# A change to a kernel

A Trainium2 kernel in raw Bass. Each change is traced through the code before it is run; then its result is given, and at the end why.

## The inputs

From the reference program:

~~~python
kernel_name = 'mk_adaln_attn_ffn_d1_seqx_r8_3fd736'
~~~

The reference program's inputs, by name, type and shape:

~~~text
x: float32 [4, 256, 256]
cond_2048: float32 [4, 256]
L0_cond_W_ih: float32 [256, 768]
L0_cond_W_hh: float32 [256, 768]
L0_cond_b_ih: float32 [768]
L0_cond_b_hh: float32 [768]
L0_attn_Wq: float32 [256, 2048]
L0_attn_bq: float32 [2048]
L0_attn_Wk: float32 [256, 2048]
L0_attn_bk: float32 [2048]
L0_attn_Wv: float32 [256, 2048]
L0_attn_bv: float32 [2048]
L0_attn_Wo: float32 [2048, 256]
L0_attn_bo: float32 [256]
L0_cond2_W_emb: float32 [256, 512]
L0_cond2_b_emb: float32 [512]
L0_cond2_g_norm: float32 [256]
L0_cond2_W_qkv: float32 [256, 768]
L0_cond2_g_q: float32 [16]
L0_cond2_g_k: float32 [16]
L0_cond2_W_out: float32 [256, 256]
L0_ffn_gate_w: float32 [16, 256]
L0_ffn_expert_gate_up: float32 [16, 352, 256]
L0_ffn_expert_down: float32 [16, 256, 176]
L0_ffn_shared_gate_up: float32 [1408, 256]
L0_ffn_shared_down: float32 [256, 704]
L0_ffn_shared_gate_vec: float32 [1, 256]
~~~

## The kernel

This version passes the check below. Parts that the changes do not touch are left out, as marked.

~~~python
from contextlib import ExitStack
import numpy as np
import concourse.bass as bass
from concourse import mybir
# ... lines 5 to 11 stand in the diff
B, T, D = 4, 256, 256
J = D // P
NT = B * T
TILES = NT // P
HALF = 512
H2, DH2 = 16, 16
TC = T // P
E, TOPK, INTER, SHARED = 16, 4, 176, 704
HID = E * INTER + SHARED
NCH = -(-HID // P)
# ... lines 22 to 29 stand in the diff
    def inc(self, instruction, by=1):
        instruction.then_inc(self.sem, by)
        self.n += by
        return self.n
def cut(place, shapes):
    views, start = [], 0
    for shape in shapes:
        n = int(np.prod(shape[1:]))
        view = place[:, start:start + n]
        views.append(view.rearrange("p (a n) -> p a n", a=shape[1]) if len(shape) == 3 else view)
        start += n
    return views
def ahead(nc, stack, tag, shapes, sems, place=None):
    tensors = cut(place, shapes.values()) if place is not None else [
        stack.enter_context(nc.sbuf_tensor(f"{n}_{tag}", s, F32)) for n, s in shapes.items()]
    held = dict(zip(shapes, tensors))
    for name in sems:
# ... lines 47 to 290 stand in the diff
        "wo": [P, 2, D + 1]},
        ("const_in", "x_in", "wkv_in0", "wkv_in1", "wo_in0", "wo_in1"))
def attention_loads(sp, dram, a, x1):
    for dst, name in ((a["mask"], "mask"), (a["ident"], "ident"), (a["bo"], "bo")):
        sp.dma_start(dst[:], dram[name]).then_inc(a["const_in"], 16)
    sp.dma_start(a["wkv"][:, 0], dram["wkv"][0]).then_inc(a["wkv_in0"], 16)
    sp.dma_start(a["wo"][:, 0], dram["wo"][0]).then_inc(a["wo_in0"], 16)
    sp.dma_start(a["wkv"][:, 1], dram["wkv"][1]).then_inc(a["wkv_in1"], 16)
    sp.dma_start(x1[:], dram["xr"]).then_inc(a["x_in"], 16)
def attention_block(nc, dram, held, wq, gruT, QT, x1, load_ahead):
    scale = float(DH1) ** -0.5
    units = H1 * B
    with ExitStack() as ctx:
        def sb(name, shape, dt=F32):
            return ctx.enter_context(nc.sbuf_tensor(name, shape, dt))
        def sem(name):
            return ctx.enter_context(nc.semaphore(name))
        mask, ident, bo, wkv, wo = held["mask"], held["ident"], held["bo"], held["wkv"], held["wo"]
        qh = sb("qh", [P, 2, B, T])
        kh = sb("kh", [P, 2, B, T])
        vh = sb("vh", [P, 2, B, TC * DH1])
        logits = sb("logits", [P, 2, 3 * P])
        probs = sb("probs", [P, 2, 3 * P])
        probsT = sb("probsT", [P, 3 * P])
        g_hi = sb("g_hi", [P, J, B, T], F32R)
        g_lo = sb("g_lo", [P, J, B, T], F32R)
        wk_hi = sb("wk_hi", [P, 2, J * P], F32R)
        wk_lo = sb("wk_lo", [P, 2, J * P], F32R)
        wo_hi = sb("wo_hi", [P, 2, D], F32R)
        wo_lo = sb("wo_lo", [P, 2, D], F32R)
        oT_hi = sb("oT_hi", [P, T], F32R)
        oT_lo = sb("oT_lo", [P, T], F32R)
        zeros = sb("zeros", [P, D])
        waiter_p = sb("waiter_p", [1, 1])
        ones = sb("ones", [1, P])
        waiter = sb("waiter", [P, 1])
        waiter_o = sb("waiter_o", [P, 1])
        rmax = sb("rmax", [P, 2, TC])
        nmax = sb("nmax", [P, 2, TC])
# ... lines 330 to 332 left out
        S = [ctx.enter_context(nc.psum_tensor(f"S{i}", [P, HALF], F32)) for i in range(2)]
# ... lines 334 to 337 left out
        q_psum, q_read = sem("q_psum_a"), sem("q_read_a")
        ones_ready, zeros_ready, g_hi_ready, g_lo_ready = (sem(n) for n in (
            "ones_ready", "zeros_ready_a", "g_hi_ready", "g_lo_ready"))
        wk_hi_written, wk_split, wo_hi_written, wo_split = (sem(n) for n in (
            "wk_hi_written", "wk_split", "wo_hi_written", "wo_split"))
        qh_ready, s_psum, k_psum, v_psum, t_psum, o_psum, op_done = (sem(n) for n in (
            "qh_ready", "s_psum", "k_psum", "v_psum", "t_psum", "o_psum", "op_done"))
        k_ready, v_ready, pT_ready, oT_hi_ready, oT_ready = (sem(n) for n in (
            "k_ready", "v_ready", "pT_ready", "oT_hi_ready", "oT_ready"))
        max_ready, nmax_ready, exp_done, rinv_ready, p_ready, x1_ready = (sem(n) for n in (
# ... lines 348 to 357 left out
        def _(sp):
            sp.wait_ge(q_read, H1 + 1)
# ... lines 360 to 374 left out
        def _(pe):
# ... lines 376 to 380 left out
            def k_unit_parts(par, b, bank):
                n = 0
                for j in range(J):
                    cols = slice(j * P, (j + 1) * P)
# ... lines 385 to 409 left out
            def left_query(n):
                place, c = H1 + (n > 0), (n - 1) % H1
                if n >= B:
                    pe.wait_ge(q_read, n - B + 1)
# ... lines 414 to 418 left out
                mm.then_inc(q_psum, 1)
# ... lines 420 to 433 left out
            pe.wait_ge(q_read, H1 + 1)
# ... lines 435 to 443 left out
            def head(i, h, par, last):
                for b in range(B):
# ... lines 446 to 475 left out
                    pe.matmul(OB[:, P:T], vh[:, par, b, DH1:2 * DH1], probsT[:, 2 * P:3 * P],
                              start=False, stop=True, skip_group_check=True).then_inc(o_psum, 1)
# ... lines 478 to 483 left out
        def _(act):
            def key(par, b, bank, n):
                act.wait_ge(k_psum, n + 1)
                nc.scalar.activation(kh[:, par, b, :], bank[:, 0:T], ACT.Identity,
                                     bias=wkv[:, par, 2 * J * P:2 * J * P + 1]).then_inc(k_ready, 1)
            def exps(n, par):
                act.wait_ge(nmax_ready, n + 1)
                for tc in range(TC):
                    c = slice(tc * P, (2 * tc + 1) * P)
                    a = nc.scalar.activation(probs[:, par, c], logits[:, par, c], ACT.Exp,
                                             bias=nmax[:, par, tc:tc + 1],
                                             accum_out=rsum[:, par, tc:tc + 1])
                a.then_inc(exp_done, 1)
            for b in range(B):
                nc.scalar.activation(g_hi[:, :, b, :], gruT[:, :, b, LEADING:],
                                     ACT.Copy).then_inc(g_hi_ready, 1)
            for b in range(B):
                key(0, b, (OB, S[1])[b % 2], b)
                for n in left_after[b]:
                    place, c = H1 + (n > 0), (n - 1) % H1
                    act.wait_ge(q_psum, n + 1)
                    nc.scalar.activation(QT[:, place, :, :, c],
                                         acc[n % B][:, 0:B * QB].rearrange("p (b t) -> p b t", b=B),
                                         ACT.Identity,
                                         bias=wq[:, c, J * P:J * P + 1]).then_inc(q_read, 1)
            exps(0, 0)
            def head(i, h, par, last):
                for b in range(B):
# ... lines 512 to 522 left out
                    nc.scalar.activation(oT_hi[:], OB[:, 0:T], ACT.Identity,
                                         bias=wo[:, par, D:D + 1]).then_inc(oT_hi_ready, 1)
            heads(act, head)
        @block.vector
        def _(dve):
            nc.vector.memset(ones[:], 1.0).then_inc(ones_ready, 1)
            nc.vector.memset(waiter[:], 0.0).then_inc(oT_ready, 1)
            nc.vector.memset(zeros[:], 0.0).then_inc(zeros_ready, 1)
            dve.wait_ge(zeros_ready, 1)
            for dst in (wo_hi[:, 1, :], wo_lo[:, 1, :], oT_hi[:], oT_lo[:]):
                nc.vector.tensor_copy(dst, zeros[:]).then_inc(zeros_ready, 1)
            for b in range(B):
                dve.wait_ge(g_hi_ready, b + 1)
                nc.vector.tensor_tensor(g_lo[:, :, b, :], gruT[:, :, b, LEADING:],
                                        g_hi[:, :, b, :].bitcast(F32),
                                        ALU.subtract).then_inc(g_lo_ready, 1)
            def value(par, b, n, bank):
                dve.wait_ge(v_psum, n + 1)
                nc.vector.tensor_copy(vh[:, par, b, :], bank[:, 0:TC * DH1]).then_inc(v_ready, 1)
# ... lines 542 to 560 left out
            def head(i, h, par, last):
                for b in range(B):
                    u = h * 4 + b
                    nxt = (b + 1) % 2
# ... lines 565 to 587 left out
        def _(pool):
            def query(h, par):
                if isinstance(h, int):
                    src = QT[:, h + 2].rearrange("p b r c -> p b (r c)")
                else:
                    src = QT[:, bass.ds(h + 2, 1)].rearrange("p o b r c -> p (o b) (r c)")
                nc.gpsimd.tensor_copy(qh[:, par], src).then_inc(qh_ready, 1)
# ... lines 595 to 640 left out
def adaln_block(nc, dram, held, x1, yT, load_ahead):
    eps, scale = 1e-6, float(DH2) ** -0.5
# ... lines 643 to 645 left out
    with ExitStack() as ctx:
        def sb(name, shape, dt=F32):
            return ctx.enter_context(nc.sbuf_tensor(name, shape, dt))
        def sem(name):
            return ctx.enter_context(nc.semaphore(name))
        wemb, bemb, gnorm, condT = held["wemb"], held["bemb"], held["gnorm"], held["condT"]
        wqkv, gqk, wout = held["wqkv"], held["gqk"], held["wout"]
        ident, parity = held["ident"], held["parity"]
# ... lines 654 to 676 left out
        bk = [ctx.enter_context(nc.psum_tensor(f"cb{i}", [P, HALF], F32)) for i in range(8)]
# ... lines 678 to 701 left out
        def _(pe):
# ... lines 703 to 719 left out
            for step in range(TILES + RUN):
                if step >= RUN and (step - RUN) % TC == 0:
# ... lines 722 to 725 left out
                    for n in range(2 * J):
# ... lines 727 to 729 left out
                        c0 = which * D + j * P
# ... lines 731 to 751 left out
            def scores(n):
                i, j, p = n // PPT, n // 4 % J, n % 4
                rows = slice(32 * p, 32 * p + 32)
# ... lines 755 to 809 left out
        def _(act):
# ... lines 811 to 818 left out
            for n in range(B * J):
                b, j = n // J, n % J
                act.wait_ge(xt_psum, n + 1)
                nc.scalar.activation(xnT[:, j, b * T:(b + 1) * T], bk[n % 4][:, 0:T], ACT.Identity,
                                     bias=emb[:, J + j, b:b + 1],
                                     scale=gain[:, j, b:b + 1]).then_inc(xt_done, 1)
            for step in range(TILES + RUN):
# ... lines 826 to 841 left out
                if step % TC == 0 and 0 < step <= TILES:
                    rows = slice(step - TC, step)
                    act.wait_ge(ss2_ready, step)
                    nc.scalar.activation(rms2[:, rows, :], ss2[:, rows, :], ACT.Sqrt, bias=epst[:],
                                         scale=1.0 / DH2).then_inc(rms2_ready, 1)
# ... lines 847 to 861 left out
        def _(dve):
            nc.vector.memset(epst[:], eps).then_inc(ss_ready, 1)
            for i in range(TILES):
                nc.vector.tensor_tensor_reduce(out=xn[:, i, :], in0=x1[:, i, :], in1=x1[:, i, :],
                                               scale=1.0, scalar=0.0, op0=ALU.mult, op1=ALU.add,
# ... lines 867 to 883 left out
            for step in range(TILES + RUN):
                if step >= RUN and (step - RUN) % TC == 0:
                    b = (step - RUN) // TC
                    for j in range(J):
                        cols = slice(b * T, (b + 1) * T)
# ... lines 889 to 901 left out
                if step < TILES:
                    dve.wait_ge(v_psum, i + 1)
                    src = bk[6 + i % 2][:, 0:D].rearrange("p (n z d) -> p n z d", z=2, d=DH2)
# ... lines 905 to 908 left out
                if normalised:
                    b, rows = step // TC - 1, slice(step - TC, step)
# ... lines 911 to 958 left out
            for n in range(4):
                m, half = n % 2, n // 2
# ... lines 961 to 999 left out
def ffn_block(nc, dram, held, x1, yT, out):
# ... lines 1001 to 1003 left out
    with ExitStack() as ctx:
        def sb(name, shape, dt=F32):
            return ctx.enter_context(nc.sbuf_tensor(name, shape, dt))
        def sem(name):
            return ctx.enter_context(nc.semaphore(name))
        gw, ident = held["gw"], held["ident"]
# ... lines 1010 to 1041 left out
        lg_psum, chain, exps, cw_ready, ct_psum, ct_done, es_done = (sem(n) for n in (
            "lg_psum", "chain", "exps", "cw_ready", "ct_psum", "ct_done", "es_done"))
        gu_ready, zeros_ready, d_ready, d_done = (sem(n) for n in (
            "gu_ready", "zeros_ready", "d_ready", "d_done"))
        hi_written, d_hi_written = sem("hi_written"), sem("d_hi_written")
        g_psum, u_psum, c_psum = (sem(n) for n in ("g_psum", "u_psum", "c_psum"))
        g_act, prod_ready, h_made, hi_ready, lo_ready = (sem(n) for n in (
            "g_act", "prod_ready", "h_made", "hi_ready", "lo_ready"))
        out_read = [sem(f"out_read{hf}") for hf in range(2)]
        t_psum, fin_ready, stored = (sem(n) for n in (
# ... lines 1052 to 1068 left out
        def _(pe):
# ... lines 1070 to 1088 left out
            def product(dst, par, c0, hf, ready):
                n = 0
                for j in range(J):
                    cols = slice((c0 + j) * P, (c0 + j + 1) * P)
                    for w, y in ((w_hi, y_hi), (w_hi, y_lo), (w_lo, y_hi)):
                        mm = pe.matmul(dst[:], w[:, par, cols], y[:, j, halves[hf]],
                                       start=(n == 0), stop=(n == 3 * J - 1))
                        n += 1
                return mm.then_inc(ready, 1)
            def summed(par, hf):
                for m in range(J):
                    cols = slice((4 + m) * P, (5 + m) * P)
# ... lines 1101 to 1130 left out
        def _(act):
            for hf in range(2):
                nc.scalar.activation(y_hi[:, :, halves[hf]], yT[:, :, halves[hf]],
                                     ACT.Copy).then_inc(y_hi_ready, 1)
# ... lines 1135 to 1137 left out
            nc.scalar.activation(es[:], lg[:, :, E], ACT.Exp, scale=-1.0).then_inc(es_done, 1)
            with act.Fori(0, NCH // 2) as i:
                for k in range(4):
# ... lines 1141 to 1146 left out
                    nc.scalar.activation(h_hi[:, k % 2, :], hT[:, k % 2, :],
                                         ACT.Copy).then_inc(hi_ready, 1)
            act.wait_ge(d_done, 2 * NCH + 3)
            for m in range(J):
                nc.scalar.activation(outT[:, m, 0:HALF], acc[2 * m][:],
                                     ACT.Copy).then_inc(out_read[0], 1)
        @block.vector
        def _(dve):
# ... lines 1155 to 1185 left out
            nc.vector.tensor_tensor(cw[:, :, 0:E], cw[:, :, 0:E],
                                    rden[:].unsqueeze(2).to_broadcast([P, TILES, E]),
                                    ALU.mult).then_inc(cw_ready, 1)
# ... lines 1189 to 1195 left out
            nc.vector.tensor_tensor(cw_parts[:, :, LO:LO + R17], cw[:], cw_hi[:].bitcast(F32),
                                    ALU.subtract).then_inc(cw_ready, 1)
            for hf in range(2):
                dve.wait_ge(y_hi_ready, hf + 1)
                nc.vector.tensor_tensor(y_lo[:, :, halves[hf]], yT[:, :, halves[hf]],
                                        y_hi[:, :, halves[hf]].bitcast(F32),
                                        ALU.subtract).then_inc(y_lo_ready, 1)
            dve.wait_ge(ct_psum, 1)
            nc.vector.tensor_copy(cwT[:, 0:HALF], GB[0:2 * LO, :]).then_inc(ct_done, 1)
            nc.vector.tensor_copy(cwT[:, HALF:NT], UB[0:2 * LO, :]).then_inc(ct_done, 1)
            with dve.Fori(0, NCH // 2) as i:
                for k in range(4):
# ... lines 1208 to 1210 left out
                    nc.vector.tensor_tensor(prod[:, k % 2, :], UB[:], act_g[:, k % 2, :],
                                            ALU.mult).then_inc(prod_ready, 1)
                    dve.wait_ge(prod_ready, u + 2)
                    dve.wait_ge(c_psum, u + 1)
                    nc.vector.tensor_tensor(hT[:, k % 2, :], CB[:], prod[:, k % 2, :],
                                            ALU.mult).then_inc(h_made, 1)
                    dve.wait_ge(hi_ready, u + 1)
                    nc.vector.tensor_tensor(h_lo[:, k % 2, :], hT[:, k % 2, :],
                                            h_hi[:, k % 2, :].bitcast(F32),
                                            ALU.subtract).then_inc(lo_ready, 1)
# ... lines 1221 to 1224 left out
            for n in range(4):
                dve.wait_ge(t_psum, n + 1)
                nc.vector.tensor_tensor(fin[:, 2 * n:2 * n + 2, :].rearrange("p i d -> p (i d)"),
                                        (GB, UB, CB, XB)[n][:],
                                        x1[:, 2 * n:2 * n + 2, :].rearrange("p i d -> p (i d)"),
                                        ALU.add).then_inc(fin_ready, 1)
        @block.gpsimd
        def _(pool):
# ... lines 1233 to 1237 left out
            nc.gpsimd.tensor_copy(w_hi[:, 1, 4 * P:6 * P], hT[:, 1, 0:D]).then_inc(zeros_ready, 1)
            nc.gpsimd.tensor_copy(w_lo[:, 1, 4 * P:6 * P], hT[:, 1, 0:D]).then_inc(zeros_ready, 1)
            with pool.Fori(0, NCH // 2) as i:
                for par in range(2):
# ... lines 1242 to 1244 left out
                    nc.gpsimd.tensor_tensor(waiter[:], wf[0:1, par, 0:1], wf[0:1, par, 0:1], ALU.add)
                    for cols, written, ready in ((slice(0, 4 * P), hi_written, gu_ready),
# ... lines 1247 to 1252 left out
                        nc.gpsimd.tensor_tensor(w_lo[:, par, cols], wf[:, par, cols],
                                                w_hi[:, par, cols].bitcast(F32),
                                                ALU.subtract).then_inc(ready, 1)
def program(nc, dram, out):
    with ExitStack() as late:
        def sb(stack, name, shape):
            return stack.enter_context(nc.sbuf_tensor(name, shape, F32))
        x1 = sb(late, "x1", [P, TILES, D])
        shared = sb(late, "shared", [P, H1 * (J * P + 1)])
        wq = shared[:].rearrange("p (h n) -> p h n", h=H1)
        adaln = adaln_buffers(nc, late, shared)
        with ExitStack() as early:
            gruT = sb(early, "gruT", [P, J, B, LEADING + T])
            QT = sb(early, "QT", [P, 2 + H1, B, QB, H1])
            attn = attention_buffers(nc, early)
            gru_block(nc, dram, wq, gruT, QT, lambda sp: attention_loads(sp, dram, attn, x1))
            attention_block(nc, dram, attn, wq, gruT, QT, x1,
                            lambda sp: adaln_loads(sp, dram, adaln))
        yT = sb(late, "yT", [P, J, NT])
        ffn = ffn_buffers(nc, late)
        adaln_block(nc, dram, adaln, x1, yT, lambda sp: ffn_loads(sp, dram, ffn))
        ffn_block(nc, dram, ffn, x1, yT, out)
def laid_out(x, cond_2048, L0_cond_W_ih, L0_cond_W_hh, L0_cond_b_ih, L0_cond_b_hh, **w):
    def rows_in(a):
        return np.ascontiguousarray(a.reshape(J, P, -1).transpose(1, 0, 2))
    def cols(a):
        return np.ascontiguousarray(a.reshape(-1, P).T)
    def heads_of(w):
        return w.reshape(J, P, H1, DH1).transpose(2, 1, 0, 3).reshape(H1, P, J * DH1)
    tri = np.where(np.tri(P, dtype=bool), 0.0, -1e30).astype(np.float32)
    d = {
        "wq": np.concatenate([heads_of(w["L0_attn_Wq"]), w["L0_attn_bq"].reshape(H1, P, 1)], 2)
        .transpose(1, 0, 2),
        "wkv": np.concatenate([heads_of(w["L0_attn_Wk"]), heads_of(w["L0_attn_Wv"]),
                               w["L0_attn_bk"].reshape(H1, P, 1)], 2),
        "wo": np.concatenate([w["L0_attn_Wo"].reshape(H1, P, D),
                              w["L0_attn_bv"].reshape(H1, P, 1)], 2),
        "bo": w["L0_attn_bo"].reshape(1, D),
        "mask": np.concatenate([tri, np.zeros((P, P), np.float32), tri], 1),
# ... lines 1292 to 1298 stand in the diff
        a = np.concatenate([gu.reshape(E * INTER, D), shared])
        return np.concatenate([a, np.zeros((NCH * P - HID, D), a.dtype)])
    def in_chunks(a):
        return a.reshape(NCH, P, J, P).transpose(0, 3, 2, 1).reshape(NCH, P, J * P)
    gu, sgu = w["L0_ffn_expert_gate_up"], w["L0_ffn_shared_gate_up"]
    down = hidden(w["L0_ffn_expert_down"].transpose(0, 2, 1), w["L0_ffn_shared_down"].T)
    owner = np.minimum(np.arange(NCH * P) // INTER, E)
    owner[HID:] = -1
    rows = np.where(np.arange(P) < 64, np.arange(P) % 32, P)
    select = (owner[None, :] == rows[:, None]).astype(np.float32)
    d.update({
        "wemb": rows_in(w["L0_cond2_W_emb"]), "bemb": cols(w["L0_cond2_b_emb"]),
        "gnorm": cols(w["L0_cond2_g_norm"]), "wqkv": rows_in(w["L0_cond2_W_qkv"]),
        "gqk": np.broadcast_to(np.concatenate([np.tile(w["L0_cond2_g_q"], H2),
                                               np.tile(w["L0_cond2_g_k"], H2)]), (P, 2 * D)),
        "wout": rows_in(w["L0_cond2_W_out"]),
        "parity": (np.arange(P)[:, None] // DH2 % 2 == np.arange(2)).astype(np.float32),
        "gw": rows_in(np.concatenate([w["L0_ffn_gate_w"], w["L0_ffn_shared_gate_vec"]]).T),
        "wf": np.concatenate([in_chunks(hidden(gu[:, :INTER], sgu[:SHARED])),
                              in_chunks(hidden(gu[:, INTER:], sgu[SHARED:])),
                              down.reshape(NCH, P, D),
                              select.reshape(P, NCH, P).transpose(1, 0, 2)], 2),
    })
    return {k: np.ascontiguousarray(a) for k, a in d.items()}
def kernel(**inputs):
    import concourse.bacc as bacc
    from concourse.bass_utils import run_bass_kernel_spmd
    arrays = laid_out(**{k: np.asarray(v) for k, v in inputs.items()})
    nc = bacc.Bacc("TRN2", target_bir_lowering=False, num_devices=1)
    dram = {n: nc.dram_tensor(f"in_{n}", a.shape, F32, kind="ExternalInput").ap()
            for n, a in arrays.items()}
    out = nc.dram_tensor("out", [NT, D], F32, kind="ExternalOutput").ap()
    program(nc, dram, out)
    result = run_bass_kernel_spmd(nc, [{f"in_{n}": a for n, a in arrays.items()}], core_ids=[0])
    return result.results[0]["out"].reshape(B, T, D)
~~~

## The check

Each version is built for the chip and then run in the instruction-level simulator with its race detector on. The run must end, and the outputs must be finite and agree with the reference within bounds. A version can fail by a data race, a semaphore race, a deadlock, NaN or inf, wrong values, a read of memory that it has not written, or a refusal by the build. The simulator fills memory that was never written with NaN and refuses most reads of bytes that still belong to an earlier tile.

## Change 1, to the kernel above

~~~diff
--- before.py
+++ after.py
@@ -5,7 +5,7 @@
 P = 128
 F32 = mybir.dt.float32
 F32R = mybir.dt.float32r
-BF16 = mybir.dt.bfloat16
+FP16 = mybir.dt.float16
 ACT = mybir.ActivationFunctionType
 ALU = mybir.AluOpType
 AX = mybir.AxisListType
@@ -22,8 +22,6 @@
 H1, DH1 = 16, 128
 QB = T // H1
 LEADING = 2 * QB
-BLOCKS = 1
-U = BLOCKS * QB
 class Count:
     def __init__(self, sem):
         self.sem, self.n = sem, 0
@@ -47,244 +45,236 @@
         held[name] = stack.enter_context(nc.semaphore(f"{name}_{tag}"))
     return held
 def gru_block(nc, dram, wq, gruT, QT, load_ahead):
+    WS, HS = 32.0, 16.0
+    GS = WS * HS
     with ExitStack() as ctx:
         def sb(name, shape, dt=F32):
             return ctx.enter_context(nc.sbuf_tensor(name, shape, dt))
         def sem(name):
             return ctx.enter_context(nc.semaphore(name))
-        xT, wih, whh, *whh_rest = cut(QT[:].rearrange("p h b t c -> p (h b t c)"),
-                                      [[P, J, NT]] + 4 * [[P, J, 3 * D]])
-        whh_part = sb("whh_part", [P, 3, J, 3 * D], BF16)
-        bias_ih = sb("bias_ih", [P, 6])
-        bias_hh = sb("bias_hh", [P, 6])
-        bias_g = sb("bias_g", [P, 4])
-        ident = sb("ident_f", [P, P])
-        identb = sb("ident_b", [P, P], BF16)
+        x0 = sb("x0", [P, J, B, QB])
+        xT = sb("xT", [P, J, B, T])
+        wih = sb("wih", [P, J, 3 * D])
+        whh = sb("whh", [P, J, 3 * D])
+        w_one = sb("w_one", [P, J, 3 * D], FP16)
+        w_two = sb("w_two", [P, J, 3 * D], FP16)
+        bias = sb("bias_rows", [P, 4 * D])
+        const = sb("const", [P, B * QB])
         condT = sb("condT", [P, J, B])
-        gates = [sb(f"gates{q}", [P, T, 24]) for q in range(3)]
-        bhn = sb("bhn", [P, 3, 8])
-        hs = sb("hs", [P, 2, 3, 16])
-        r_scan = sb("r_scan", [P, 32])
-        t_scan = sb("t_scan", [P, 32])
+        hq = sb("hq", [P, 2, 2, 16], FP16)
+        H = sb("H", [P, 2, 16])
+        r_scan = sb("r_scan", [P, 24])
+        t_scan = sb("t_scan", [P, 24])
         u_scan = sb("u_scan", [P, 16])
         nv_scan = sb("nv_scan", [P, 16])
-        r_sum = sb("r_sum", [P, 8])
         z_sum = sb("z_sum", [P, 8])
         z_gate = sb("z_gate", [P, 8])
-        bank = [ctx.enter_context(nc.psum_tensor(f"gb{i}", [P, HALF], F32)) for i in range(7)]
-        R, Z, N = bank[4:7]
-        loaded = {n: sem(f"ld_{n}") for n in ("x0", "x1", "wih", "whh", "small", "wq")}
-        gi_psum, gi_sbuf, bias_ready = sem("gi_psum"), sem("gi_sbuf"), sem("bias_ready")
-        whh_split, whh_ready = sem("whh_split"), sem("whh_ready")
-        gates_split, split_dve = sem("gates_split"), sem("split_dve")
-        r_psum, z_psum, scan_in = sem("r_psum"), sem("z_psum"), sem("scan_in")
-        r_sum_ready, z_sum_ready, z_ready = sem("r_sum_ready"), sem("z_sum_ready"), sem("z_ready")
-        npre_ready, hin_ready = sem("npre_ready"), sem("hin_ready")
+        q_bank = [ctx.enter_context(nc.psum_tensor(f"gq{i}", [P, HALF], F32)) for i in range(2)]
+        R, Z, N = [[ctx.enter_context(nc.psum_tensor(f"g{g}{i}", [P, HALF], F32))
+                    for i in range(2)] for g in "rzn"]
+        loaded = {n: sem(f"ld_{n}") for n in ("x0", "xT", "wih", "whh", "bias", "cond", "wq")}
+        bias_zero, const_ready, wih_ready = sem("bias_zero"), sem("const_ready"), sem("wih_ready")
+        x_ready, w_one_ready, w_ready = sem("x_ready"), sem("w_one_ready"), sem("w_ready")
+        cleared, started = sem("cleared"), sem("started")
+        r_psum, z_psum, n_psum = sem("r_psum"), sem("z_psum"), sem("n_psum")
+        r_ready, z_sum_ready, z_ready = sem("r_ready"), sem("z_sum_ready"), sem("z_ready")
+        u_ready, t_ready, n_ready, zh_ready = sem("u_ready"), sem("t_ready"), sem("n_ready"), sem("zh_ready")
         q_psum, q_read = sem("q_psum"), sem("q_read")
-        h_new, h_rest, h_ready, h_stored = sem("h_new"), sem("h_rest"), sem("h_ready"), sem("h_stored")
-        def high(ap):
-            return ap.bitcast(BF16)[:, 1::2]
+        h_one, h_new, h_two, h_stored = sem("h_one"), sem("h_new"), sem("h_two"), sem("h_stored")
         def part(par, q):
-            return hs[:, par, q, 1::2]
-        def part_high(par, q):
-            return hs[:, par, q, :].bitcast(BF16)[:, 3::4]
+            return hq[:, par, q, 1::2]
+        def state(par):
+            return H[:, par, 1::2]
+        def query_of(t):
+            blk, k = t // QB, t % QB
+            place, c = blk + (k > 0), (k - 1) % H1
+            return (place, c) if place >= 2 else None
+        queries = [t for t in range(T) if query_of(t)]
         block = ctx.enter_context(nc.Block())
         @block.sync
         def _(sp):
-            sp.dma_start(xT[:, :, 0:HALF], dram["xT"][:, :, 0:HALF]).then_inc(loaded["x0"], 16)
-            sp.dma_start(wih, dram["wih"]).then_inc(loaded["wih"], 16)
-            sp.dma_start(xT[:, :, HALF:NT], dram["xT"][:, :, HALF:NT]).then_inc(loaded["x1"], 16)
-            sp.dma_start(whh, dram["whh"]).then_inc(loaded["whh"], 16)
-            for dst, name in ((bias_ih, "bias_ih"), (bias_hh, "bias_hh"), (condT, "condT"),
-                              (ident, "ident")):
-                sp.dma_start(dst[:], dram[name]).then_inc(loaded["small"], 16)
+            sp.dma_start(whh[:], dram["whh"]).then_inc(loaded["whh"], 16)
+            sp.dma_start(x0[:], dram["x0"]).then_inc(loaded["x0"], 16)
+            sp.dma_start(wih[:], dram["wih"]).then_inc(loaded["wih"], 16)
+            sp.dma_start(condT[:], dram["condT"]).then_inc(loaded["cond"], 16)
+            sp.wait_ge(bias_zero, 1)
+            sp.dma_start(bias[0:2, :], dram["gru_bias"]).then_inc(loaded["bias"], 16)
+            sp.dma_start(xT[:].rearrange("p j b t -> p j (b t)"), dram["xT"]).then_inc(loaded["xT"], 16)
             sp.dma_start(wq, dram["wq"]).then_inc(loaded["wq"], 16)
             load_ahead(sp)
         @block.tensor
         def _(pe):
+            def sums_of(blk, g):
+                par, mi = blk % 2, g % 2
+                if g < 2:
+                    return R[par][:, 0:QB * 8].rearrange("p (t m b) -> p m b t", m=2, b=B)[:, mi]
+                if g < 4:
+                    return Z[par][:, 0:QB * 16].rearrange("p (t m b q) -> p m q b t", m=2, b=B, q=2)[:, mi, 0]
+                return N[par][:, 0:QB * 24].rearrange("p (t m b q) -> p m q b t", m=2, b=B, q=3)[
+                    :, mi, 2 if g < 6 else 1]
+            def inputs(blk, n):
+                g, k = ((g, k) for g in (0, 1, 2, 3, 4, 5, 6, 7) for k in range(3 if g < 6 else 1))\
+                    .__next__() if n == 0 else places[n]
+                src = x0[:] if blk == 0 else xT[:, :, :, blk * QB:(blk + 1) * QB]
+                if k == 0:
+                    pe.matmul(sums_of(blk, g), bias[:, g * P:(g + 1) * P],
+                              const[:].rearrange("p (b t) -> p b t", b=B), start=(g in (0, 2, 4)),
+                              stop=False, skip_group_check=True)
+                else:
+                    pe.matmul(sums_of(blk, g), wih[:, k - 1, g * P:(g + 1) * P], src[:, k - 1],
+                              start=False, stop=False, skip_group_check=True)
+            places = [(g, k) for g in range(8) for k in range(3 if g < 6 else 1)]
+            pe.wait_ge(loaded["bias"], 16)
+            pe.wait_ge(const_ready, 1)
             pe.wait_ge(loaded["x0"], 16)
-            pe.wait_ge(loaded["wih"], 16)
-            for n in range(12):
-                m, half = n % 6, n // 6
-                if n == 6:
-                    pe.wait_ge(loaded["x1"], 16)
-                if n >= 4:
-                    pe.wait_ge(gi_sbuf, n - 3)
+            pe.wait_ge(wih_ready, 1)
+            for n in range(len(places)):
+                inputs(0, n)
+            def product(out, w, g, mi, hh, par, qs):
                 for j in range(J):
-                    mm = pe.matmul(bank[n % 4][:], wih[:, j, m * P:(m + 1) * P],
-                                   xT[:, j, half * HALF:(half + 1) * HALF],
-                                   start=(j == 0), stop=(j == J - 1))
-                mm.then_inc(gi_psum, 1)
-            pe.wait_ge(split_dve, 1)
-            pe.wait_ge(whh_ready, 3)
-            pe.wait_ge(h_stored, 1)
-            pe.wait_ge(loaded["wq"], 16)
-            def queries(place, c, n):
-                pe.wait_ge(q_read, n + 1)
-                for j in range(J):
-                    src = gruT[:, j, :, bass.ds(place * QB, QB)]
-                    mm = pe.matmul(bank[(c + 1) % 2][:, 0:B * QB].rearrange("p (b t) -> p b t", b=B),
-                                   wq[:, c, j * P:(j + 1) * P], src,
-                                   start=(j == 0), stop=(j == J - 1))
-                mm.then_inc(q_psum, 1)
-            with pe.Fori(0, T // U) as i:
-                for k in range(U):
-                    t, cur = i * U + k, k % 2
-                    if k % QB == 1:
+                    rows = slice((g * 2 + mi) * P, (g * 2 + mi + 1) * P)
+                    src = hq[:, par, qs, 8 * j + 1:8 * j + 8:2]
+                    mm = pe.matmul(out, w[:, j, rows], src, start=False, stop=False,
+                                   skip_group_check=True)
+                return mm
+            for t in range(T):
+                blk, k, cur = t // QB, t % QB, t % 2
+                bp = blk % 2
+                r = R[bp][:, k * 8:(k + 1) * 8].rearrange("p (m b) -> p m b", m=2)
+                z = Z[bp][:, k * 16:(k + 1) * 16].rearrange("p (m b q) -> p m q b", m=2, q=2)
+                n = N[bp][:, k * 24:(k + 1) * 24].rearrange("p (m b q) -> p m q b", m=2, q=3)
+                if t == 0:
+                    pe.wait_ge(w_one_ready, 1)
+                    pe.wait_ge(w_ready, 1)
+                pe.wait_ge(h_one, t + 1)
+                for mi in range(J):
+                    product(r[:, mi], w_two, 0, mi, 0, cur, 0)
+                for mi in range(J):
+                    product(r[:, mi], w_one, 0, mi, 0, cur, 0)
+                for mi in range(J):
+                    product(z[:, mi, 0], w_two, 1, mi, 0, cur, 0)
+                pe.wait_ge(h_two, t + 1)
+                for mi in range(J):
+                    mm = product(r[:, mi], w_one, 0, mi, 1, cur, 1)
+                mm.then_inc(r_psum, 1)
+                for mi in range(J):
+                    mm = product(z[:, mi], w_one, 1, mi, 2, cur, slice(0, 2))
+                mm.then_inc(z_psum, 1)
+                for mi in range(J):
+                    product(n[:, mi, 1], w_two, 2, mi, 0, cur, 0)
+                for mi in range(J):
+                    mm = product(n[:, mi, 1::-1], w_one, 2, mi, 2, cur, slice(0, 2))
+                mm.then_inc(n_psum, 1)
+                if t == 2 * QB:
+                    pe.wait_ge(loaded["wq"], 16)
+                if query_of(t):
+                    place, c = query_of(t)
+                    m = queries.index(t)
+                    if c == 0:
                         pe.wait_ge(h_stored, t)
-                    blk = i * BLOCKS + k // QB
-                    queries(blk + (k % QB > 0), (k - 1) % H1, blk * H1 + k % QB)
-                    pe.wait_ge(z_sum_ready, t + 1)
-                    for q in range(3):
-                        for dst, c0 in ((R, 0), (Z, 8)):
-                            g = gates[q][:, bass.ds(t, 1), c0:c0 + 8].rearrange("p a b -> p (a b)")
-                            pe.matmul(dst[:, 0:24:3], identb[:], high(g), start=(q == 0),
-                                      stop=False, skip_group_check=True)
-                    pe.wait_ge(npre_ready, t + 1)
-                    for q in range(3):
-                        g = gates[q][:, bass.ds(t, 1), 16:24].rearrange("p a b -> p (a b)")
-                        pe.matmul(N[:, 3:32:4], identb[:], high(g), start=(q == 0), stop=False,
-                                  skip_group_check=True)
-                        pe.matmul(N[:, 0:32:4], identb[:], high(bhn[:, q, :]), start=False,
-                                  stop=False, skip_group_check=True)
-                    pe.wait_ge(h_ready, t + 1)
-                    for dst, width, m0, done in ((R, 3, 0, r_psum), (Z, 3, 2, z_psum),
-                                                 (N, 4, 4, scan_in)):
-                        for mi in range(J):
-                            out = dst[:, mi * B * width:(mi + 1) * B * width] \
-                                .rearrange("p (b q) -> p b q", q=width)[:, :, 0:3]
-                            for q in range(3):
-                                for j in range(J):
-                                    w = whh_part[:, q, j, (m0 + mi) * P:(m0 + mi + 1) * P]
-                                    h = hs[:, cur, :, 8 * j:8 * j + 8].bitcast(BF16)[:, :, 3::4] \
-                                        .rearrange("p q b -> p b q")
-                                    mm = pe.matmul(out, w, h, start=False, stop=False,
-                                                   skip_group_check=True)
-                        mm.then_inc(done, 1)
+                    if m >= 2:
+                        pe.wait_ge(q_read, m - 1)
+                    for j in range(J):
+                        mm = pe.matmul(q_bank[m % 2][:, 0:B * QB].rearrange("p (b t) -> p b t", b=B),
+                                       wq[:, c, j * P:(j + 1) * P],
+                                       gruT[:, j, :, place * QB:(place + 1) * QB],
+                                       start=(j == 0), stop=(j == J - 1))
+                    mm.then_inc(q_psum, 1)
+                if blk + 1 < T // QB:
+                    if t == 0:
+                        pe.wait_ge(loaded["xT"], 16)
+                    for i in range(k * len(places) // QB, (k + 1) * len(places) // QB):
+                        inputs(blk + 1, i)
         @block.scalar
         def _(act):
-            act.wait_ge(bias_ready, 1)
-            for n in range(12):
-                m, half = n % 6, n // 6
-                gate, mi = m // 2, m % 2
-                act.wait_ge(gi_psum, n + 1)
-                c0 = gate * 8 + mi * B + half * 2
-                out = gates[0][:, :, c0:c0 + 2].rearrange("p t b -> p b t")
-                bias = bias_g[:, m:m + 1] if gate < 2 else bias_ih[:, m:m + 1]
-                nc.scalar.activation(out, bank[n % 4][:].rearrange("p (b t) -> p b t", b=2),
-                                     ACT.Identity, bias=bias).then_inc(gi_sbuf, 1)
-            def query(place, c, n):
-                act.wait_ge(q_psum, n + 1)
-                dst = QT[:, bass.ds(place, 1)].rearrange("p o b t c -> p (o b) t c")
-                nc.scalar.activation(dst[:, :, :, c],
-                                     bank[(c + 1) % 2][:, 0:B * QB].rearrange("p (b t) -> p b t", b=B),
-                                     ACT.Identity, bias=wq[:, c, J * P:J * P + 1]) \
-                                         .then_inc(q_read, 1)
-            with act.Fori(0, T // U) as i:
-                for k in range(U):
-                    t = i * U + k
-                    act.wait_ge(r_sum_ready, t + 1)
-                    nc.scalar.activation(r_scan[:, 3::4], r_sum[:], ACT.Sigmoid) \
-                        .then_inc(scan_in, 1)
-                    act.wait_ge(z_sum_ready, t + 2)
-                    nc.scalar.activation(z_gate[:], z_sum[:], ACT.Sigmoid).then_inc(z_ready, 1)
-                    nc.scalar.activation(u_scan[:, 1::2], z_sum[:], ACT.Sigmoid, scale=-1.0)
-                    act.wait_ge(npre_ready, t + 2)
-                    nc.scalar.activation(nv_scan[:, 0::2], t_scan[:, 3::4],
-                                         ACT.Tanh).then_inc(hin_ready, 1)
-                    blk = i * BLOCKS + k // QB
-                    query(blk + (k % QB > 0), (k - 1) % H1, blk * H1 + k % QB)
+            act.wait_ge(loaded["whh"], 16)
+            nc.scalar.activation(w_one[:].rearrange("p j n -> p (j n)"),
+                                 whh[:].rearrange("p j n -> p (j n)"), ACT.Copy,
+                                 scale=WS).then_inc(w_one_ready, 1)
+            for t in range(T):
+                bp, k = t // QB % 2, t % QB
+                if t == 0:
+                    act.wait_ge(cleared, 4)
+                act.wait_ge(r_psum, t + 1)
+                nc.scalar.activation(r_scan[:, 2::3], R[bp][:, k * 8:(k + 1) * 8], ACT.Sigmoid,
+                                     scale=1.0 / GS).then_inc(r_ready, 1)
+                act.wait_ge(z_sum_ready, t + 1)
+                nc.scalar.activation(z_gate[:], z_sum[:], ACT.Sigmoid,
+                                     scale=1.0 / GS).then_inc(z_ready, 1)
+                act.wait_ge(t_ready, t + 1)
+                nc.scalar.activation(nv_scan[:, 0::2], t_scan[:, 2::3], ACT.Tanh,
+                                     scale=1.0 / GS).then_inc(n_ready, 1)
+                if query_of(t):
+                    place, c = query_of(t)
+                    m = queries.index(t)
+                    act.wait_ge(q_psum, m + 1)
+                    nc.scalar.activation(QT[:, place, :, :, c],
+                                         q_bank[m % 2][:, 0:B * QB].rearrange("p (b t) -> p b t", b=B),
+                                         ACT.Identity, bias=wq[:, c, J * P:J * P + 1]) \
+                                             .then_inc(q_read, 1)
         @block.vector
         def _(dve):
-            dve.wait_ge(loaded["small"], 64)
-            nc.vector.tensor_tensor(bias_g[:], bias_ih[:, 0:4], bias_hh[:, 0:4],
-                                    ALU.add).then_inc(bias_ready, 1)
-            nc.vector.memset(r_scan[:], 0.0).then_inc(bias_ready, 1)
-            nc.vector.memset(u_scan[:], 0.0).then_inc(bias_ready, 1)
-            nc.vector.memset(hs[:], 0.0).then_inc(bias_ready, 1)
-            dve.wait_ge(bias_ready, 4)
-            nc.vector.memset(r_scan[:, 1::4], 1.0).then_inc(bias_ready, 1)
-            nc.vector.memset(r_scan[:, 2::4], 1.0).then_inc(bias_ready, 1)
-            nc.vector.tensor_copy(identb[:], ident[:]).then_inc(bias_ready, 1)
-            nc.vector.memset(bhn[:], 0.0).then_inc(bias_ready, 1)
-            dve.wait_ge(bias_ready, 8)
-            for mi in range(J):
-                nc.vector.tensor_scalar(bhn[:, 0, mi * B:(mi + 1) * B], bhn[:, 0, mi * B:(mi + 1) * B],
-                                        bias_hh[:, 4 + mi:5 + mi], None,
-                                        ALU.add).then_inc(bias_ready, 1)
-            nc.vector.tensor_copy(part(0, 0), condT[:].rearrange("p j b -> p (j b)")) \
-                .then_inc(bias_ready, 1)
-            dve.wait_ge(bias_ready, 11)
-            dve.wait_ge(loaded["whh"], 16)
-            src = whh.rearrange("p j n -> p (j n)")
-            for q in range(2):
-                rest = whh_rest[q].rearrange("p j n -> p (j n)")
-                nc.vector.tensor_tensor(rest, src, high(src), ALU.subtract).then_inc(whh_split, 1)
-                dve.wait_ge(whh_split, q + 1)
-                nc.vector.tensor_tensor(bhn[:, q + 1, :], bhn[:, q, :], high(bhn[:, q, :]),
-                                        ALU.subtract).then_inc(bias_ready, 1)
-                nc.vector.tensor_tensor(part(0, q + 1), part(0, q), part_high(0, q),
-                                        ALU.subtract).then_inc(bias_ready, 1)
-                dve.wait_ge(bias_ready, 13 + 2 * q)
-                src = rest
-            for n in range(12):
-                dve.wait_ge(gi_sbuf, n + 1)
-                m, half = n % 6, n // 6
-                c0 = m // 2 * 8 + m % 2 * B + half * 2
-                for q in range(2):
-                    a = gates[q][:, :, c0:c0 + 2]
-                    nc.vector.tensor_tensor(gates[q + 1][:, :, c0:c0 + 2], a,
-                                            a.bitcast(BF16)[:, :, 1::2],
-                                            ALU.subtract).then_inc(gates_split, 1)
-                    dve.wait_ge(gates_split, 2 * n + q + 1)
-            nc.vector.memset(bias_g[:], 0.0).then_inc(q_read, 2)
-            nc.vector.memset(t_scan[:], 0.0).then_inc(npre_ready, 1)
-            nc.vector.memset(r_sum[:], 0.0).then_inc(z_sum_ready, 1)
-            nc.vector.memset(z_sum[:], 0.0).then_inc(h_ready, 1)
-            nc.vector.memset(nv_scan[:], 0.0).then_inc(split_dve, 1)
-            with dve.Fori(0, T // U) as i:
-                for k in range(U):
-                    t, cur = i * U + k, k % 2
-                    nxt = 1 - cur
-                    dve.wait_ge(r_psum, t + 1)
-                    nc.vector.tensor_reduce(r_sum[:], R[:, 0:24].rearrange("p (m q) -> p m q", q=3),
-                                            AX.X, ALU.add).then_inc(r_sum_ready, 1)
-                    dve.wait_ge(z_psum, t + 1)
-                    nc.vector.tensor_reduce(z_sum[:], Z[:, 0:24].rearrange("p (m q) -> p m q", q=3),
-                                            AX.X, ALU.add).then_inc(z_sum_ready, 1)
-                    dve.wait_ge(scan_in, 2 * t + 2)
-                    nc.vector.tensor_tensor_scan(t_scan[:], r_scan[:], N[:, 0:32], 0.0, ALU.mult,
-                                                 ALU.add).then_inc(npre_ready, 1)
-                    dve.wait_ge(z_ready, t + 1)
-                    nc.vector.tensor_tensor(nv_scan[:, 1::2], z_gate[:], part(cur, 0),
-                                            ALU.mult).then_inc(hin_ready, 1)
-                    dve.wait_ge(h_stored, t + 1)
-                    dve.wait_ge(hin_ready, 2 * t + 2)
-                    nc.vector.tensor_tensor_scan(hs[:, nxt, 0, :], u_scan[:], nv_scan[:], 0.0,
-                                                 ALU.mult, ALU.add).then_inc(h_new, 1)
-                    dve.wait_ge(h_new, t + 1)
-                    nc.vector.tensor_tensor(part(nxt, 1), part(nxt, 0), part_high(nxt, 0),
-                                            ALU.subtract).then_inc(h_rest, 1)
-                    dve.wait_ge(h_rest, t + 1)
-                    nc.vector.tensor_tensor(part(nxt, 2), part(nxt, 1), part_high(nxt, 1),
-                                            ALU.subtract).then_inc(h_ready, 1)
+            nc.vector.memset(const[:], GS).then_inc(const_ready, 1)
+            nc.vector.memset(r_scan[:], 0.0).then_inc(cleared, 1)
+            nc.vector.memset(u_scan[:], 0.0).then_inc(cleared, 1)
+            nc.vector.memset(hq[:], 0.0).then_inc(cleared, 1)
+            dve.wait_ge(cleared, 3)
+            nc.vector.memset(r_scan[:, 1::3], 1.0).then_inc(cleared, 1)
+            dve.wait_ge(loaded["cond"], 16)
+            first = condT[:].rearrange("p j b -> p (j b)")
+            nc.vector.tensor_scalar(part(0, 0), first, HS, None, ALU.mult).then_inc(h_one, 1)
+            nc.vector.tensor_scalar(state(0), first, HS, None, ALU.mult).then_inc(started, 1)
+            dve.wait_ge(h_one, 1)
+            dve.wait_ge(started, 1)
+            nc.vector.tensor_tensor(part(0, 1), state(0), part(0, 0), ALU.subtract) \
+                .then_inc(h_two, 1)
+            dve.wait_ge(loaded["wih"], 16)
+            flat = wih[:].rearrange("p j n -> p (j n)")
+            nc.vector.tensor_scalar(flat, flat, GS, None, ALU.mult).then_inc(wih_ready, 1)
+            dve.wait_ge(w_one_ready, 1)
+            nc.vector.scalar_tensor_tensor(out=w_two[:].rearrange("p j n -> p (j n)"),
+                                           in0=whh[:].rearrange("p j n -> p (j n)"), scalar=WS,
+                                           in1=w_one[:].rearrange("p j n -> p (j n)"),
+                                           op0=ALU.mult, op1=ALU.subtract).then_inc(w_ready, 1)
+            for t in range(T):
+                bp, k, cur = t // QB % 2, t % QB, t % 2
+                nxt = 1 - cur
+                dve.wait_ge(z_psum, t + 1)
+                nc.vector.tensor_reduce(z_sum[:], Z[bp][:, k * 16:(k + 1) * 16]
+                                        .rearrange("p (m q) -> p m q", q=2),
+                                        AX.X, ALU.add).then_inc(z_sum_ready, 1)
+                dve.wait_ge(r_ready, t + 1)
+                dve.wait_ge(n_psum, t + 1)
+                nc.vector.tensor_tensor_scan(t_scan[:], r_scan[:], N[bp][:, k * 24:(k + 1) * 24], 0.0,
+                                             ALU.mult, ALU.add).then_inc(t_ready, 1)
+                dve.wait_ge(z_ready, t + 1)
+                nc.vector.tensor_tensor(nv_scan[:, 1::2], z_gate[:], state(cur),
+                                        ALU.mult).then_inc(zh_ready, 1)
+                dve.wait_ge(h_stored, t + 1)
+                dve.wait_ge(zh_ready, t + 1)
+                dve.wait_ge(u_ready, t + 1)
+                dve.wait_ge(n_ready, t + 1)
+                nc.vector.tensor_tensor_scan(hq[:, nxt, 0, :], u_scan[:], nv_scan[:], 0.0,
+                                             ALU.mult, ALU.add).then_inc(h_one, 1)
+                nc.vector.tensor_tensor_scan(H[:, nxt, :], u_scan[:], nv_scan[:], 0.0,
+                                             ALU.mult, ALU.add).then_inc(h_new, 1)
+                dve.wait_ge(h_one, t + 2)
+                dve.wait_ge(h_new, t + 1)
+                nc.vector.tensor_tensor(part(nxt, 1), state(nxt), part(nxt, 0), ALU.subtract) \
+                    .then_inc(h_two, 1)
         @block.gpsimd
         def _(pool):
+            nc.gpsimd.memset(bias[:], 0.0).then_inc(bias_zero, 1)
             nc.gpsimd.memset(gruT[:, :, :, 0:LEADING], 0.0).then_inc(h_stored, 1)
-            pool.wait_ge(loaded["whh"], 16)
-            for q, src in enumerate((whh, *whh_rest)):
-                if q:
-                    pool.wait_ge(whh_split, q)
-                nc.gpsimd.tensor_copy(whh_part[:, q].rearrange("p j n -> p (j n)"),
-                                      high(src.rearrange("p j n -> p (j n)"))) \
-                                          .then_inc(whh_ready, 1)
-            with pool.Fori(0, T // U) as i:
-                for k in range(U):
-                    t, nxt = i * U + k, 1 - k % 2
-                    pool.wait_ge(h_new, t + 1)
-                    nc.gpsimd.tensor_copy(
-                        gruT[:, :, :, bass.ds(t + LEADING, 1)].rearrange("p j b o -> p (j b o)"),
-                        part(nxt, 0)).then_inc(h_stored, 1)
+            for t in range(T):
+                nxt = 1 - t % 2
+                pool.wait_ge(z_ready, t + 1)
+                nc.gpsimd.tensor_scalar(u_scan[:, 1::2], z_gate[:], -HS, HS, ALU.mult,
+                                        ALU.add).then_inc(u_ready, 1)
+                pool.wait_ge(h_new, t + 1)
+                nc.gpsimd.tensor_scalar(
+                    gruT[:, :, :, LEADING + t].rearrange("p j b -> p (j b)"),
+                    state(nxt), 1.0 / HS, 0.0, ALU.mult, ALU.add).then_inc(h_stored, 1)
 def attention_buffers(nc, stack):
     return ahead(nc, stack, "attn", {
         "mask": [P, 3 * P], "ident": [P, P], "bo": [1, D], "wkv": [P, 2, 2 * J * P + 1],
@@ -1292,7 +1282,9 @@
         "xr": np.ascontiguousarray(x.reshape(TILES, P, D).transpose(1, 0, 2)),
         "xT": rows_in(x.reshape(NT, D).T),
         "wih": rows_in(L0_cond_W_ih), "whh": rows_in(L0_cond_W_hh),
-        "bias_ih": cols(L0_cond_b_ih), "bias_hh": cols(L0_cond_b_hh),
+        "x0": x.transpose(2, 0, 1)[:, :, 0:QB].reshape(J, P, B, QB).transpose(1, 0, 2, 3),
+        "gru_bias": np.stack([np.concatenate([L0_cond_b_ih, L0_cond_b_hh[2 * D:]]),
+                              np.concatenate([L0_cond_b_hh[:2 * D], np.zeros(2 * D, np.float32)])]),
         "condT": rows_in(cond_2048.T), "ident": np.eye(P, dtype=np.float32),
     }
     def hidden(gu, shared):
~~~

### Trace

1. Hunks in order.
   - BF16 becomes FP16.
   - BLOCKS and U go.
   - `gru_block` is rewritten. Weights and state are split into two FP16 parts scaled by WS=32 and HS=16. PSUM is now `q_bank` (2) plus R, Z, N (2 each). The loops are unrolled over T=256, and input products go straight into PSUM.
   - Semaphores such as `h_one`, `h_two`, `h_new`, `u_ready` and `loaded["wq"]` are new or moved.
   - `laid_out` gains `x0` and `gru_bias` and drops `bias_ih` and `bias_hh`.

2. Space. PSUM use is 2+6=8 tensors of [P, 512] F32, one 2 KiB bank each, which is exactly the 8 banks. In SBUF, `gates` (3 × 24576 B) and `whh_part` (9216 B) leave. The new arrivals are x0 2048, xT 8192, wih and whh 6144 each, w_one and w_two 3072 each, and bias 4096. The block shrinks.

3. Biases. `gru_bias` row 0 is b_ih (768) plus b_hh[512:] (256), and row 1 is b_hh[:512] plus 512 zeros; both are 1024 = 4*D wide. Is the remainder of `bias` defined? Pool memsets all of it, `sp.wait_ge(bias_zero, 1)` precedes the DMA of rows 0:2, and PE waits `loaded["bias"]`. That covers 128 partitions.

4. Accumulation flags. `start=(g in (0, 2, 4))` stands in `inputs` at k==0. The Trainium skill's PSUM page says such a matmul clears the written bits over the whole bank, and a later matmul without the flag overwrites where the bit is clear. Group 1 therefore overwrites its own columns, and 5, 6, 7 do likewise in N. The untouched columns, q=1 of Z and q=0 of N, are overwritten at j=0 and added to at j=1. `n[:, mi, 1::-1]` sends h part 0 to index 1 and part 1 to index 0. With r_scan = 0, 1, r the scan gives r*(N0+N1)+N2, the GRU formula. Whether a negative-step slice is accepted cannot be read from the lines.

5. Does preloading the next block clear a bank still being read? There are 20 places, with trip k taking k*20//16 to (k+1)*20//16: k=0 issues place 0, and k=15 issues 18 and 19. At t=16, block 2 starts in bank 0, last read at t=15. PE at t=16 has passed `h_one` ≥ 17, which DVE reached only after `n_ready`, `t_ready`, `r_ready` and the Z reduce of t=15. All bank-0 reads are over.

6. PSUM bank conflicts within a step. ACT reads R[bp] after `r_psum`; PE then writes Z[bp], N[bp] and the other parity. PE returns to R[bp] only after `h_one` t+2, which follows `r_ready` t+1. DVE's reads of Z and N likewise precede its `h_one`. No pair is left unordered.

7. State buffers. hq[nxt] written at t was read by PE at t-1; DVE has waited `n_psum` t+1, and the skill says matmuls complete in program order. H[nxt] was read by Pool at step t-2; `h_stored` ≥ t+1 means Pool step t-1 is finished (initial 1, step t brings t+2). `part(nxt,1)` waits `h_one` t+2 and `h_new` t+1. First trip: `h_one`=1, `h_two`=1 and `started`=1 come from the initialisation. Last trip, t=255: waits of 256 or 257 are reached.

8. Scan operands. u_scan even entries stay 0 from the memset; odd entries are 16(1-z), written by Pool after `z_ready`. Is u_scan overwritten while DVE still scans? `z_ready` t+1 follows `z_sum_ready` t+1, issued after DVE waited `h_one` and `h_new` of t-1. nv_scan odd entries hold z*H and even entries n; DVE waits `zh_ready`, `u_ready` and `n_ready`. The result is HS*h, and Pool stores it times 1/HS.

9. Inputs. `wih` is scaled in place after `loaded["wih"]`, and PE waits `wih_ready`. `w_two` follows `w_one_ready`, and PE waits `w_one_ready` and `w_ready` at t=0. `xT` is awaited at t=0, before its first use for block 1.

10. Queries. With QB=256//16=16, `query_of(t)` gives place = blk + (k>0), c = (k-1)%16, and accepts place ≥ 2. t=16 gives place 1, refused. t=17 (blk 1, k 1) gives place 2, c 0, accepted: the first query. t=32 (blk 2, k 0) gives place 2, c 15. At t=17, `pe.wait_ge(h_stored, t)` asks 17, so Pool step 15 is stored, and place 2 covers gruT columns 32 to 47. That data is ready. The banks alternate under `q_read` ≥ m-1.

11. Who orders `wq` before t=17? The only PE wait on it is `if t == 2 * QB: pe.wait_ge(loaded["wq"], 16)`, that is t=32. Matmuls at t=17 to 31 (15 queries, c 0 to 14) read `wq[:, c, j * P:(j + 1) * P]` earlier on the same queue. The removed code waited `loaded["wq"]` before its loop.

12. Could another wait cover it? `sp` issues wq after xT, and PE waits xT at t=0, but completion of xT says nothing of a later DMA. The skill's DMA page makes the completion semaphore the ordering a kernel author has. No other wait names `loaded["wq"]`; ACT's bias read `wq[:, c, J * P:J * P + 1]` follows only `q_psum`. Hence the DMA write and these PE and ACT reads of `shared` are unordered.

13. Weighing. The unordered pair exists on every schedule, even if the load usually lands well before step 17, in which case the values would look right. The negative-step slice is only an open question about the builder. The forecast is a data race on `wq`, first met at the query of t=17.

Verdict before the run: it fails with a data race (chance of passing: 5 in 100).

### Result

The version failed with a data race.

~~~text
RaceCondition: Single-core race (core 0)
READ(shared) without proper synchronization with prior op WRITE(shared) that updates ld_wq to 16, but this READ only waited on ld_wq >= 0. The prior op is SDMA packets on HWDGE queue of SP (qSPDynamicHW) engines 0,1,2,3,4,5,6,7,8,9,10,11,12,13,14,15 (#6 on engine 0).
Prior Instruction I-59 :  SP DMACopy out=[dt.float32@shared_set:[[4112, 128], [1, 4112]]] in=[dt.float32@in_wq_set:[[4112, 128], [1, 4112]]] queue=qSPDynamicHW mode=Copy oob_is_err=True cce_op=AluOpType.bypass single_packet=False ant_dge_precooked=True  update:S[ld_wq]+=16
Current Instruction I-658 :  PE Matmult wait:S[h_stored]>=17 out=[dt.float32@gq0_set:[[512, 128], [1, 64]]] in=[dt.float32@gruT_set+32:[[2304, 128], [288, 4], [1, 16]], dt.float32@shared_set:[[4112, 128], [1, 128]]] start_tensor_calc=True stop_tensor_calc=False tile_size=(128, 128) tile_position=(0, 0) 
~~~

## Trying a fix

Step 11 found it. In the message, `READ(shared)` is I-658, the query matmul at t=17, with `h_stored`>=17; `WRITE(shared)` is I-59, the `wq` load raising `ld_wq` to 16, of which PE awaited 0. The wait must precede the first query, whose step is `queries[0]`.

~~~diff
--- before.py
+++ after.py
@@ -166,5 +166,5 @@
                     mm = product(n[:, mi, 1::-1], w_one, 2, mi, 2, cur, slice(0, 2))
                 mm.then_inc(n_psum, 1)
-                if t == 2 * QB:
+                if t == queries[0]:
                     pe.wait_ge(loaded["wq"], 16)
                 if query_of(t):
~~~

`queries[0]` is 17, so PE waits for 16 on `ld_wq` before its first read of `wq`; later queries follow on its queue. ACT reads the bias column only after `q_psum`, hence after that wait. The load depends on nothing from the queries, so no cycle arises, and no count or space changes. The remaining risk is a hidden fault after t=17, above all the accuracy of the two FP16 parts; the recounted waits and banks looked sound. Chance of passing: 88 in 100.

The patched version passed the check.

The run confirms that the wait before the first query closes the fault and that no later fault trips the check, accuracy of the two FP16 parts included. The patched version was not run on a chip. This is a cure, and no more order than needed: `queries[0]` follows the query schedule, the steps before t=17 keep their overlap with the load, and no part of the change is given up.

## Why change 1 failed

The rule that decides the case comes from the Trainium skill's DMA page: the data of a DMA is known to have landed only once the full count on its completion semaphore has arrived. Before the change, `pe.wait_ge(loaded["wq"], 16)` stood ahead of PE's loop and so protected every query. A chip has the same missing order and could read bytes of `shared` that the load has not yet written; the load likely lands well before step 17, but nothing guarantees it (not run).

The trace in hindsight. Step 11 decided it, using the schedule worked out in step 10. Step 12 holds: it ruled out the `xT` wait as cover.

Step 2 is false in one number: "x0 2048". `x0` is [P, J, B, QB], so 2*4*16 = 128 F32 values, 512 bytes per partition; the conclusion that the block shrinks holds.

Step 4 left open whether `n[:, mi, 1::-1]` is accepted. The failing version ran as far as the race and the patched version keeps that slice and passes, so the build and the simulator accept it. Step 12 also named ACT's bias read as unordered; the message does not name that pair, and the patched version orders it through PE's wait and `q_psum`.

To carry over. When a rewrite moves a load's completion wait from before a loop into a trip condition, compute the first trip that reads the buffer and compare it with the trip of the wait; an earlier DMA's semaphore on the same queue does not stand in for it.
